# A change to a kernel

A Trainium2 kernel in raw Bass. Each change is traced through the code before it is run; then its result is given, and at the end why.

## The inputs

From the reference program:

~~~python
kernel_name = 'mk_adj_ffn_d2_adj_r2_713ed9'
~~~

The reference program's inputs, by name, type and shape:

~~~text
x: float32 [2048, 128]
adj: int32 [2048, 2048]
L0_gnn_W_gcn: float32 [127, 127]
L0_gnn_W_att: float32 [128, 128]
L0_gnn_a_att: float32 [256, 1]
L0_ffn_weight: float32 [128, 128]
L0_ffn_bias: float32 [128]
L1_gnn_W: float32 [128, 128]
L1_gnn_a: float32 [256, 1]
L1_ffn_Wq_pk: float32 [128, 1024]
L1_ffn_pk_keys: float32 [2, 128, 8, 64]
L1_ffn_Wq: float32 [128, 1024]
L1_ffn_keys_table: float32 [131072, 128]
L1_ffn_values_table: float32 [131072, 128]
L1_ffn_Wo: float32 [1024, 128]
~~~

## The kernel

This version passes the check below. Parts that the changes do not touch are left out, as marked.

~~~python
from contextlib import ExitStack
import concourse.bass as bass
from concourse import mybir
F32 = mybir.dt.float32
BF16 = mybir.dt.bfloat16
I32 = mybir.dt.int32
U32 = mybir.dt.uint32
ALU = mybir.AluOpType
ACT = mybir.ActivationFunctionType
X = mybir.AxisListType.X
P = 128
N = 2048
T = N // P
D = 128
G = 4
GT = T // G
GC = N // G
HEADS = 8
NKEY = 128
TOPK = 16
DK = D // 2
NKV = NKEY * NKEY
# ... lines 23 to 31 left out
LNS_EPS = 1e-8
ALPHA = 0.2
RING = 4
# ... lines 35 to 40 stand in the diff
GROUPS = [(0, 2), (2, 6), (6, 10), (10, 14), (14, 16)]
GROUP_AT = {21: 0, 47: 1, 62: 2}
QUERY_AT = {22: 0, 33: 1, 48: 2, 57: 3}
# ... lines 44 to 52 left out
STAIRS = [(0, 1, 16), (1, 1, 8), (2, 2, 5), (4, 4, 3), (8, 8, 1)]
NCAND = sum(n * w for _, n, w in STAIRS)
# ... lines 55 to 57 left out
    def one(self):
        self.n += 1
        return 1
def build(nc, x_d, adj_d, wg_d, watt_d, aatt_d, wffn_d, bffn_d, wgat_d, agat_d, wpkq_d, pkk_d, table_d, wo_d, out_d):
    with ExitStack() as ctx:
        def sb(name, shape, dt=F32):
            return ctx.enter_context(nc.sbuf_tensor(name, shape, dt))
        def sem(name):
            return ctx.enter_context(nc.semaphore(name))
        ps = ctx.enter_context(nc.psum_tensor("ps", [P, 8, 512], F32))
# ... lines 68 to 70 left out
        ring = sb("ring", [P, RING, TOPK, 2 * D])
# ... lines 72 to 84 left out
        maskb = ring[:, :, :, :].rearrange("p r k c -> p (r k c)").bitcast(BF16).rearrange("p (t n) -> p t n", t=T)
        ptg = work[:, 0:N].rearrange("p (s n) -> p s n", s=4)
        normed = ptg[:, 3, :].rearrange("p (t d) -> p t d", t=4)
        stagedf = staged[:, :, :].bitcast(F32)
        def prow_of(layer, t):
            s = t % ROW_SLOTS[layer]
            return prow[:, s, :] if s < 3 else stagedf[:, s - 3, :]
        kv = work[:, 0:2 * N].rearrange("p (t c) -> p t c", t=T)
        kT = work[:, 2 * N:3 * N]
        prob = work[:, 3 * N:5 * N].rearrange("p (s n) -> p s n", s=2)
        ident = sb("ident", [P, P])
        causal = sb("causal", [P, P])
        iota = sb("iota", [P, NCAND])
# ... lines 98 to 120 left out
        keyd = sb("keyd", [P, 2 * NKEY])
# ... lines 122 to 124 left out
        sim = sb("sim", [P, 2, 2 * NKEY])
        simr = sb("simr", [P, 2, NKEY])
        pos = sb("pos", [P, 2, TOPK], U32)
        half = sb("half", [P, 2, 2, TOPK])
        cand = sb("cand", [P, 2, NCAND])
        candr = sb("candr", [P, NCAND])
        best = sb("best", [P, 2, TOPK])
        bpos = sb("bpos", [P, TOPK], U32)
# ... lines 133 to 150 stand in the diff
        prec = sb("prec", [P, 4])
        oT = sb("oT", [P, P])
        in_w, in_wg, in_fold, in_adj = sem("in_w"), sem("in_wg"), sem("in_fold"), [sem(f"in_adj{i}") for i in range(3)]
        in_x = [sem(f"in_x{i}") for i in range(G)]
        fold_full, fold_sb, norm_ok = sem("fold_full"), sem("fold_sb"), sem("norm_ok")
        u_full, u_copied, squares_ok, elu_ok = sem("u_full"), sem("u_copied"), sem("squares_ok"), sem("elu_ok")
        s_raw, s2c_ok, factor_ok, bias_ok = sem("s_raw"), sem("s2c_ok"), sem("factor_ok"), sem("bias_ok")
        abs_full, sig_ok = sem("abs_full"), sem("sig_ok")
        const_pool = sem("const_pool")
        wg_zero, const_ok, sign_ok = sem("wg_zero"), sem("const_ok"), sem("sign_ok")
        staged_free, dve_done = sem("staged_free"), sem("dve_done")
        to_act, from_act = sem("to_act"), sem("from_act")
        rows_ready, tr_full, tr_sb = sem("rows_ready"), sem("tr_full"), sem("tr_sb")
        prep_sb = sem("prep_sb")
        abs_ready, sgn_full, sgn_sb = sem("abs_ready"), sem("sgn_full"), sem("sgn_sb")
        t_ready, wide_full, s2w_ok = sem("t_ready"), sem("wide_full"), sem("s2w_ok")
        p_ready, p_used, pt_full, pt_sb = sem("p_ready"), sem("p_used"), sem("pt_full"), sem("pt_sb")
        hp_full, hp_free, sums_ok = sem("hp_full"), sem("hp_free"), sem("sums_ok")
        h_full, h_sb, s2_full, s2_sb = sem("h_full"), sem("h_sb"), sem("s2_full"), sem("s2_sb")
        bank7_free, act_ln = sem("bank7_free"), sem("act_ln")
        head_in, head_used, wo_in, wo_used = sem("head_in"), sem("head_used"), sem("wo_in"), sem("wo_used")
        qp_full, qp_sb, sim_full, sim_sb, sim_free = sem("qp_full"), sem("qp_sb"), sem("sim_full"), sem("sim_sb"), sem("sim_free")
# ... lines 173 to 178 stand in the diff
        out_ready, out_done = sem("out_ready"), sem("out_done")
        block = ctx.enter_context(nc.Block())
        @block.sync
        def _(sp):
# ... lines 183 to 191 left out
            def load_head(h):
                sp.dma_start(wpkq[:, :], wpkq_d[h]).then_inc(head_in, 16)
                sp.dma_start(keyd[0:DK, 0:NKEY], pkk_d[h, 0:DK, :]).then_inc(head_in, 16)
                sp.dma_start(keyd[DK:2 * DK, NKEY:2 * NKEY], pkk_d[h, DK:2 * DK, :]).then_inc(head_in, 16)
# ... lines 196 to 198 left out
            with sp.Fori(1, HEADS) as h:
# ... lines 200 to 212 left out
        def _(pool):
            nc.gpsimd.memset(wg, 0.0).then_inc(wg_zero, 1)
            nc.gpsimd.memset(keyd[:, :], 0.0).then_inc(const_pool, 1)
            nc.gpsimd.memset(ident[:, :], 0.0).then_inc(const_pool, 1)
# ... lines 217 to 219 left out
            nc.gpsimd.affine_select(out=ident[:, :], in_=ident[:, :], compare_op=ALU.not_equal, fill=1.0,
# ... lines 221 to 223 left out
            nc.gpsimd.iota(iota[:, :], pattern=[[1, NCAND]], base=0, channel_multiplier=0,
# ... lines 225 to 227 left out
            for g in range(G):
                pool.wait_ge(norm_ok, G + g + 1)
                part = xs[:, g * GT:(g + 1) * GT, :]
                nc.gpsimd.tensor_tensor(part, part, bffn[:, :].unsqueeze(1).to_broadcast([P, GT, D]), ALU.add).then_inc(bias_ok, 1)
            def gather(t):
                pool.wait_ge(rows_full, 1)
                pool.sem_inc(rows_full, -1)
                pool.wait_ge(slot_free, 1)
                pool.sem_inc(slot_free, -1)
# ... lines 237 to 243 stand in the diff
                    gather(t)
        @block.vector
        def _(dve):
# ... lines 247 to 249 left out
            def bc(a, w):
                return a.unsqueeze(2).to_broadcast([P, T, w])
# ... lines 252 to 257 left out
            def variance(lo, hi):
# ... lines 259 to 262 left out
                v.tensor_scalar(S[0][:, lo:hi], mv[:, lo:hi, 1], LN_EPS, None, ALU.add).then_inc(to_act, 1)
            def inverse(lo, hi):
# ... lines 265 to 270 left out
                v.tensor_scalar(tmp, tmp, -0.5, 1.5, ALU.mult, ALU.add).then_inc(dve_done, c.one())
# ... lines 272 to 297 left out
            v.scalar_tensor_tensor(S[4], S[5], 1.0, S[6], ALU.add, ALU.mult).then_inc(dve_done, c.one())
# ... lines 299 to 301 left out
            v.tensor_scalar(wabs[:, :], wabs[:, :], LNS_EPS, None, ALU.add).then_inc(prep_sb, 1)
            dve.wait_ge(squares_ok, G)
            v.tensor_scalar(S[3], S[3], NORM2_MIN, None, ALU.max).then_inc(to_act, 1)
            def tangent_squares(g):
# ... lines 306 to 308 left out
                for i in range(GT):
                    t = g * GT + i
                    v.tensor_tensor_reduce(hB[:, t, 1:D], s2t[:, t, 1:D], s2t[:, t, 1:D], 1.0, 0.0,
                                           ALU.mult, ALU.add, S[10][:, t:t + 1]).then_inc(dve_done, c.one())
            tangent_squares(0)
            ask()
            v.tensor_tensor(S[9], S[5], S[8], ALU.add).then_inc(to_act, 1)
# ... lines 316 to 347 left out
            v.scalar_tensor_tensor(S[7], S[11], ARC_ROOT, S[6], ALU.max, ALU.add).then_inc(to_act, 1)
# ... lines 349 to 364 left out
            def masked(layer, t):
                col = slice(t, t + 1)
                if layer == 0:
# ... lines 368 to 371 left out
                    if t >= ROW_SLOTS[0]:
                        dve.wait_ge(p_used, 1)
                        dve.sem_inc(p_used, -1)
                    v.tensor_tensor_reduce(prow_of(0, t), s2b[:, :], maskb[:, t, :], 1.0, LOWEST,
                                           ALU.add, ALU.max, mrow[:, t:t + 1]).then_inc(dve_done, c.one())
                    dve.wait_ge(dve_done, c.n)
                    v.tensor_tensor(mq[:, col], mrow[:, col], s1[:, col], ALU.add).then_inc(dve_done, c.one())
# ... lines 379 to 387 left out
                row = prow_of(1, t)
                v.tensor_tensor_reduce(row, row, maskb[:, t, :], 1.0, LOWEST,
                                       ALU.add, ALU.max, mrow[:, col]).then_inc(dve_done, c.one())
                dve.wait_ge(dve_done, c.n)
                v.tensor_scalar(nb[:, col], mrow[:, col], -1.0, None, ALU.mult).then_inc(t_ready, 1)
                if t % RING == RING - 1:
                    dve.sem_inc(slot_free, 1)
            def lifted(t):
                if t >= ROW_SLOTS[1]:
                    dve.wait_ge(p_used, 1)
                    dve.sem_inc(p_used, -1)
                v.scalar_tensor_tensor(prow_of(1, t), s2w[:, :], lift[:, t:t + 1], s2b[:, :],
                                       ALU.add, ALU.max).then_inc(dve_done, c.one())
# ... lines 401 to 408 left out
            def rows_done(layer):
                dve.wait_ge(p_used, ROW_SLOTS[layer])
                dve.sem_inc(p_used, -ROW_SLOTS[layer])
# ... lines 412 to 414 left out
            def early_elu_out(g):
                cols = slice(g * GC, (g + 1) * GC)
                ask()
                v.scalar_tensor_tensor(uf[:, cols], hT[:, cols], -1.0, uf[:, cols], ALU.add, ALU.max).then_inc(elu_ok, 1)
# ... lines 419 to 435 left out
            def elu_in(g):
                lo, hi = GROUPS[g]
                part = u[:, lo:hi, :]
# ... lines 439 to 441 left out
                v.tensor_tensor(part, part, rinv[:, lo:hi].unsqueeze(2).to_broadcast([P, hi - lo, D]), ALU.mult).then_inc(dve_done, c.one())
                dve.wait_ge(dve_done, c.n)
                v.tensor_scalar(fin[:, 0:hi - lo, :], part, 0.0, None, ALU.min).then_inc(to_act, 1)
            def elu_out(g):
                lo, hi = GROUPS[g]
                part = fin[:, 0:hi - lo, :]
                ask()
                v.scalar_tensor_tensor(part, part, -1.0, u[:, lo:hi, :], ALU.add, ALU.max).then_inc(dve_done, c.one())
                dve.wait_ge(dve_done, c.n)
                v.tensor_tensor(xs[:, lo:hi, :], xs[:, lo:hi, :], part, ALU.add).then_inc(dve_done, c.one())
# ... lines 452 to 458 left out
                v.tensor_scalar(S[0][:, lo:hi], mv[:, lo:hi, 1], LN_EPS, None, ALU.add).then_inc(to_act, 1)
            def normal(g):
# ... lines 461 to 467 left out
                v.tensor_scalar(tmp, tmp, -0.5, 1.5, ALU.mult, ALU.add).then_inc(dve_done, c.one())
# ... lines 469 to 474 left out
            v.tensor_scalar(S[4], S[3], 1.0, None, ALU.add).then_inc(dve_done, c.one())
# ... lines 476 to 480 left out
            v.scalar_tensor_tensor(S[13], S[7], ARC_ROOT, S[6], ALU.max, ALU.add).then_inc(to_act, 1)
# ... lines 482 to 486 left out
            for g in range(G):
                four = slice(g * GT, (g + 1) * GT)
                v.tensor_tensor(xn[:, four, :], u[:, four, :],
                                S[15][:, four].unsqueeze(2).to_broadcast([P, GT, D]), ALU.mult).then_inc(to_act, 1)
            for g in range(G):
                four = slice(g * GT, (g + 1) * GT)
                ask()
                v.tensor_scalar(hB[:, four, :], xn[:, four, :], 0.5, 0.5, ALU.mult, ALU.add).then_inc(sig_ok, 1)
                if g >= 2:
                    dve.wait_ge(sig_ok, g + 1)
                    for t in range(g * GT, (g + 1) * GT):
                        v.tensor_tensor_reduce(u[:, t, 1:D], hB[:, t, 1:D], hB[:, t, 1:D], 1.0, 0.0,
                                               ALU.mult, ALU.add, S[3][:, t:t + 1]).then_inc(dve_done, c.one())
# ... lines 500 to 511 left out
            for t in range(T):
                v.scalar_tensor_tensor(xs[:, t, 1:D], hB[:, t, 1:D], S[10][:, t:t + 1], xs[:, t, 1:D],
                                       ALU.mult, ALU.add).then_inc(dve_done, c.one())
            ask()
            v.tensor_tensor(xs[:, :, 0], xs[:, :, 0], S[1], ALU.add).then_inc(dve_done, c.one())
# ... lines 517 to 525 left out
            for g in range(G):
                cols = slice(g * GC, (g + 1) * GC)
                dve.wait_ge(abs_full, g + 1)
                v.tensor_scalar(hT[:, cols], hT[:, cols], LNS_EPS, None, ALU.add).then_inc(abs_ready, 1)
            for g in range(G):
# ... lines 531 to 536 left out
                v.tensor_tensor(xsf[:, cols], xsf[:, cols], xnf[:, cols], ALU.add).then_inc(dve_done, c.one())
# ... lines 538 to 553 left out
            def settle():
                dve.wait_ge(dve_done, c.n)
            def find_start(t):
                s = t % 2
                dve.wait_ge(sim_sb, 1)
# ... lines 559 to 565 stand in the diff
                    one = sim[:, s, p * NKEY:(p + 1) * NKEY]
                    v.match_replace(simr[:, p, :], half[:, p, 0, 0:8], one, LOWEST)
                    v.max_index(pos[:, p, 0:8], half[:, p, 0, 0:8], one)
            def find_second(t):
                for p in range(2):
                    v.max(half[:, p, 0, 8:16], simr[:, p, :])
            def find_index(t):
                for p in range(2):
                    v.max_index(pos[:, p, 8:16], half[:, p, 0, 8:16], simr[:, p, :])
            def find_rows(t):
                v.tensor_copy(half[:, 0, 1, :], pos[:, 0, :])
                v.tensor_scalar(half[:, 1, 1, :], pos[:, 1, :], float(NKEY), hoff[:, 0:1], ALU.mult, ALU.add)
            def find_pairs(t):
                at = 0
                for i0, n, w in STAIRS:
                    out = cand[:, :, at:at + n * w].rearrange("p c (i j) -> p c i j", i=n)
                    first = half[:, 0, :, i0:i0 + n].unsqueeze(3).to_broadcast([P, 2, n, w])
                    second = half[:, 1, :, 0:w].unsqueeze(2).to_broadcast([P, 2, n, w])
                    v.tensor_tensor(out, first, second, ALU.add)
                    at += n * w
            def find_best(t):
                v.tensor_copy(cand_ps, cand[:, 1, :])
                v.max(best[:, t % 2, 0:8], cand[:, 0, :])
            def find_best_replace(t):
                v.match_replace(candr[:, :], best[:, t % 2, 0:8], cand[:, 0, :], LOWEST)
                v.max_index(bpos[:, 0:8], best[:, t % 2, 0:8], cand[:, 0, :])
                v.tensor_scalar(nbest[:, t % 2:t % 2 + 1], best[:, t % 2, 0:1], -1.0, None, ALU.mult)
            def find_best_second(t):
# ... lines 594 to 624 stand in the diff
                v.reduce_max(nmax[:, t % 2:t % 2 + 1],
                             ps[:, 4:8, :].rearrange("p b n -> p (b n)")[:, 0:(t + 1) * P], X,
                             negate=True).then_inc(nmax_full, 1)
            def add_out_1(t):
                dve.wait_ge(proj_full, 1)
                dve.sem_inc(proj_full, -1)
                v.reciprocal(prec[:, t % 4:t % 4 + 1], psum_row[:, t % 4:t % 4 + 1])
            def add_out_2(t):
                if t == T - 1:
# ... lines 634 to 764 stand in the diff
            lift_in(1)
            masked(1, 1)
# ... lines 767 to 776 left out
            find_halves(0)
            find_all(0)
            masked(1, 9)
            masked(1, 10)
            find_halves(1)
            find_all(1)
            weigh(0)
# ... lines 784 to 790 left out
            find_halves(2)
            find_all(2)
            weigh(1)
            elu_in(2)
            masked(1, 15)
            elu_out(2)
            find_halves(3)
# ... lines 798 to 832 stand in the diff
            dve.wait_ge(s_full, 1)
            dve.sem_inc(s_full, -1)
            v.reduce_max(npart[:, 1:2], ps[:, 7, :], X, negate=True)
            v.drain()
            v.tensor_tensor(nmax[:, 1:2], npart[:, 0:1], npart[:, 1:2], ALU.min).then_inc(nmax_full, 1)
            add_out_1(T - 2)
            v.drain()
            add_out_2(T - 2)
            add_out_1(T - 1)
            v.drain()
            v.scalar_tensor_tensor(xs[:, T - 1, :], ps[:, 1, P:2 * P], prec[:, 3:4], xs[:, T - 1, :],
                                   ALU.mult, ALU.add).then_inc(out_ready, 1)
        @block.scalar
        def _(act):
# ... lines 847 to 861 left out
            def turned(reader):
                for g in range(G):
                    act.wait_ge(tr_full, 1)
                    act.sem_inc(tr_full, -1)
                    s.activation(aT[:, g * GC:(g + 1) * GC], ps[:, g, :], ACT.Copy).then_inc(reader, 1)
# ... lines 867 to 892 left out
            def turned(g):
                act.wait_ge(tr_full, 1)
                act.sem_inc(tr_full, -1)
                s.activation(aT[:, g * GC:(g + 1) * GC], ps[:, g, :], ACT.Copy).then_inc(tr_sb, 1)
            def squares(g, of, out, to):
                for i in range(GT):
                    t = g * GT + i
                    ins = s.activation(to[:, t, 1:D], of(t), ACT.Square, accum_out=out[:, t:t + 1])
# ... lines 901 to 903 left out
            s.activation(fold[:, 0, :], ps[:, 4, 0:P], ACT.Copy).then_inc(fold_sb, 1)
            norm_roots()
            act.wait_ge(fold_full, 2)
            s.activation(wga, ps[:, 5, 0:P], ACT.Copy)
            s.activation(work[:, 2 * N + D:2 * N + 3 * D], ps[:, 5, P:3 * P], ACT.Copy).then_inc(fold_sb, 1)
            for g in range(G):
                turned(g)
                if g == 0:
                    act.wait_ge(fold_full, 3)
                    s.activation(w12[:, :, :].rearrange("p l k -> p (l k)"), ps[:, 6, 0:4], ACT.Copy).then_inc(fold_sb, 1)
# ... lines 914 to 932 left out
            for t in range(T):
                ins = s.activation(hB[:, t, :], ps[:, 4 + t // GT, t % GT * P:(t % GT + 1) * P], ACT.Copy, scale=S[9][:, t:t + 1])
                if t % GT == GT - 1:
                    ins.then_inc(h_sb, 1)
            def attend(layer):
                def turned_probs(n):
                    act.wait_ge(pt_full, 1)
                    act.sem_inc(pt_full, -1)
                    s.activation(ptg[:, n % 3, :], ps[:, TURN_BANKS[n % 3], :], ACT.Copy).then_inc(pt_sb, 1)
                def probs(t):
                    row = prow_of(layer, t)
                    act.wait_ge(t_ready, 1)
                    act.sem_inc(t_ready, -1)
                    s.activation(row, row, ACT.Exp, bias=nb[:, t:t + 1],
# ... lines 947 to 985 left out
            def summed(t):
                act.wait_ge(hp_full, 1)
                act.sem_inc(hp_full, -1)
                s.activation(u[:, t, :], ps[:, OUT_BANKS[1][t % len(OUT_BANKS[1])], 0:D], ACT.Copy).then_inc(sums_ok, 1)
# ... lines 990 to 1002 left out
            def group_out(g):
# ... lines 1004 to 1006 left out
                s.activation(aT[:, lo * P:hi * P], ps[:, 7, 0:(hi - lo) * P], ACT.Copy).then_inc(bank7_free, 1)
            def query_out():
                act.wait_ge(qp_full, 1)
                act.sem_inc(qp_full, -1)
                s.activation(qpk[:, :], ps[:, 7, 0:P], ACT.Copy).then_inc(qp_sb, 1)
            def sim_out(t):
                act.wait_ge(sim_full, 1)
                act.sem_inc(sim_full, -1)
                s.activation(sim[:, t % 2, :], ps[:, 7, 2 * P:4 * P], ACT.Copy).then_inc(sim_sb, 1)
                s.activation(qT[:, t % 8, :], ps[:, 7, P:2 * P], ACT.Copy, scale=QSCALE).then_inc(bank7_free, 1)
            def exp_best(t):
                act.wait_ge(best_ready, 1)
# ... lines 1019 to 1024 stand in the diff
                    early_exp(3)
                act.wait_ge(elu_ok, g + 1)
# ... lines 1027 to 1053 left out
            for w in range(G):
                act.wait_ge(wide_full, G + w + 1)
                s.activation(s2w[:, w * GC:(w + 1) * GC], s2b[:, w * GC:(w + 1) * GC], ACT.Copy, scale=ALPHA).then_inc(s2w_ok, 1)
            for g in range(G):
                act.wait_ge(h_full, 1)
                act.sem_inc(h_full, -1)
                s.activation(hBf[:, g * GC:(g + 1) * GC], ps[:, ROW_BANKS[g], :], ACT.Copy).then_inc(h_sb, 1)
# ... lines 1061 to 1066 stand in the diff
                rows_in(g)
                group_out(g)
            def project_out(t):
                act.wait_ge(qp_full, 1)
                act.sem_inc(qp_full, -1)
                s.activation(qpk[:, :], ps[:, 2, 0:P], ACT.Copy)
                s.activation(qT[:, t % 8, :], ps[:, 2, P:2 * P], ACT.Copy, scale=QSCALE).then_inc(qp_sb, 1)
# ... lines 1074 to 1077 left out
                s.activation(sim[:, t % 2, :], ps[:, 3, 0:2 * P], ACT.Copy).then_inc(sim_sb, 1)
            def softmax(t):
                act.wait_ge(nmax_full, 1)
                act.sem_inc(nmax_full, -1)
                L = (t + 1) * P
                s.activation(prob[:, t % 2, 0:L], ps[:, 4:8, :].rearrange("p b n -> p (b n)")[:, 0:L], ACT.Exp,
                             bias=nmax[:, t % 2:t % 2 + 1], accum_out=psum_row[:, t % 4:t % 4 + 1]).then_inc(prob_full, 1)
# ... lines 1085 to 1090 stand in the diff
                    act.sem_inc(pt_full, -1)
                    s.activation(pts[:, (parity + b) % 2, 0:n * P], ps[:, 2 + (parity + b) % 2, 0:n * P],
                                 ACT.Copy).then_inc(pt_sb, 1)
                act.wait_ge(ot_full, 1)
                act.sem_inc(ot_full, -1)
                s.activation(oT[:, :], ps[:, 1, 0:P], ACT.Copy).then_inc(ot_sb, 1)
            def key_out(t):
                act.wait_ge(kt_full, 1)
                act.sem_inc(kt_full, -1)
                s.activation(kT[:, t * P:(t + 1) * P], ps[:, 2, 0:P], ACT.Copy).then_inc(kt_sb, 1)
            def step(t, first, last):
                if not (last and t >= T - AHEAD + 1):
# ... lines 1103 to 1119 stand in the diff
                for t in range(T):
                    step(t, False, False)
            for t in range(T):
                step(t, False, True)
            softmax(T - 1)
            turned_out(T - 1, PARITY[T - 1])
        @block.tensor
        def _(pe):
            m = nc.tensor
            def turn(g, passes):
                pe.wait_ge(norm_ok, passes * G + g + 1)
                for i in range(GT):
                    ins = m.transpose(ps[:, g, i * P:(i + 1) * P], xn[:, g * GT + i, :], ident[:, :])
# ... lines 1133 to 1135 left out
            m.transpose(ps[:, 4, 0:P], wg, ident[:, :]).then_inc(fold_full, 1)
# ... lines 1137 to 1140 left out
            m.transpose(ps[:, 5, 2 * P:3 * P], wgat[:, :], ident[:, :]).then_inc(fold_full, 1)
# ... lines 1142 to 1165 left out
            def widen(g):
                for i in range(GT):
                    t = g * GT + i
                    ins = m.matmul(ps[:, WIDE_BANKS[g], i * P:(i + 1) * P], s2c[:, t:t + 1].to_broadcast([P, P]), ident[:, :],
# ... lines 1170 to 1180 left out
            def attend(layer):
                blocks = [(t, b) for t in range(T) for b in range(T // 4)]
                banks = len(OUT_BANKS[layer])
                def turn_probs(n):
# ... lines 1185 to 1188 left out
                    row = prow_of(layer, t)
                    for i in range(4):
                        j = 4 * b + i
                        ins = m.transpose(ps[:, TURN_BANKS[n % 3], i * P:(i + 1) * P], row[:, j * P:(j + 1) * P], ident[:, :])
                    ins.then_inc(pt_full, 1)
                def sum_probs(n):
# ... lines 1195 to 1203 left out
                    for i in range(4):
# ... lines 1205 to 1207 left out
                        if b == 1 and i == 0:
                            ins.then_inc(p_used, 1)
# ... lines 1210 to 1233 left out
            def group(g):
# ... lines 1235 to 1240 left out
                for i in range(hi - lo):
                    ins = m.transpose(ps[:, 7, i * P:(i + 1) * P], normed[:, i, :], ident[:, :])
# ... lines 1243 to 1274 left out
            def direct(g):
                pe.wait_ge(tr_sb, 1)
                pe.sem_inc(tr_sb, -1)
                m.matmul(ps[:, g, :], w12[:, 1, 1:2].to_broadcast([P, P]), aT[:, g * GC:(g + 1) * GC],
# ... lines 1279 to 1298 left out
                direct(g)
            own_terms(0)
            own_terms(1)
# ... lines 1302 to 1310 stand in the diff
            pe.sem_inc(bank7_free, -1)
            def project(t):
                if t == 0:
# ... lines 1314 to 1318 left out
                m.matmul(ps[:, 2, 0:P], wpkq[:, 0:D], cols, start=True, stop=True)
                m.matmul(ps[:, 2, P:2 * P], wpkq[:, D:2 * D], cols, start=True, stop=True).then_inc(qp_full, 1)
                pe.wait_ge(qp_sb, 1)
# ... lines 1322 to 1329 stand in the diff
                pe.sem_inc(kt_sb, -1)
                past_scores(t)
                own_scores(t)
# ... lines 1333 to 1337 left out
            def own_scores(t):
                own = ps[:, 4 + t // 4, t * P % 512:t * P % 512 + P]
                m.matmul(own, ident[:, :], causal[:, :], start=True, stop=False)
                m.matmul(own, qT[:, t % 8, :], kT[:, t * P:(t + 1) * P], start=False, stop=True).then_inc(s_full, 1)
# ... lines 1342 to 1348 stand in the diff
                        ins = m.transpose(ps[:, 2 + (parity + b) % 2, j % 4 * P:(j % 4 + 1) * P],
# ... lines 1350 to 1357 stand in the diff
                    pe.wait_ge(pt_sb, 1)
                    pe.sem_inc(pt_sb, -1)
                    for j in range(4 * b, min(4 * b + 4, t + 1)):
# ... lines 1361 to 1366 stand in the diff
                        own_scores(key)
                        turn_probs(b + 1)
                ins.then_inc(ot_full, 1)
                if t == 0:
                    pe.wait_ge(wo_in, 16)
                    pe.sem_inc(wo_in, -16)
# ... lines 1373 to 1404 stand in the diff
    import numpy as np
    import concourse.bacc as bacc
    from concourse.bass_utils import run_bass_kernel_spmd
    wpk = np.asarray(L1_ffn_Wq_pk).reshape(D, 2, HEADS, DK).transpose(2, 0, 1, 3).reshape(HEADS, D, 2 * DK)
    wq = np.asarray(L1_ffn_Wq).reshape(D, HEADS, D).transpose(1, 0, 2)
    arrays = {
# ... lines 1411 to 1419 left out
        "w_pkq": np.concatenate([wpk, wq], axis=2),
        "pk_keys": np.asarray(L1_ffn_pk_keys).transpose(2, 0, 3, 1).reshape(HEADS, 2 * DK, NKEY),
        "table": np.concatenate([np.asarray(L1_ffn_keys_table), np.asarray(L1_ffn_values_table)], axis=1),
        "w_o": np.asarray(L1_ffn_Wo).reshape(HEADS, D, D),
# ... lines 1424 to 1431 left out
~~~

## The check

Each version is built for the chip and then run in the instruction-level simulator with its race detector on. The run must end, and the outputs must be finite and agree with the reference within bounds. A version can fail by a data race, a semaphore race, a deadlock, NaN or inf, wrong values, a read of memory that it has not written, or a refusal by the build. The simulator fills memory that was never written with NaN and refuses most reads of bytes that still belong to an earlier tile.

## Change 1, to the kernel above

~~~diff
--- before.py
+++ after.py
@@ -35,6 +35,7 @@
 QUARTERS = 4
 QK = TOPK // QUARTERS
 AHEAD = 4
+ROWS = 2 * RING
 ROW_SLOTS = (3, 6)
 OUT_BANKS = ((0, 1, 5, 6), (1, 5, 6))
 TURN_BANKS = (2, 3, 4)
@@ -133,18 +134,20 @@
         bposf = sb("bposf", [P, TOPK])
         pick = sb("pick", [P, TOPK, NCAND])
         rowf = sb("rowf", [P, TOPK])
-        rows = sb("rows", [P, RING, TOPK], U32)
+        rows = sb("rows", [P, ROWS, TOPK], U32)
         nbest = sb("nbest", [P, 2])
         wexp = sb("wexp", [P, 2, TOPK])
         wsum = sb("wsum", [P, 2])
         wrec = sb("wrec", [P, 2])
         wgt = sb("wgt", [P, 4, TOPK])
         hoff = sb("hoff", [P, 1])
-        acc = sb("acc", [P, 2, 2 * D])
         fin = sb("fin", [P, 4, D])
-        acc_ps = ps[:, 0, 0:2 * D]
+        kv_ps, end_ps = ps[:, 1, 2 * D:4 * D], ps[:, 0, 0:2 * D]
         iota_ps = ps[:, 0, 2 * D:2 * D + NCAND]
-        cand_ps = ps[:, 0, 3 * D:3 * D + NCAND]
+        cand_ps = ps[:, 0, 2 * D + NCAND:2 * D + 2 * NCAND]
+        ident_ps = ps[:, 0, 3 * D:4 * D]
+        def diag(t):
+            return stagedf[:, 1 + t % 2, :].rearrange("p (k n) -> p k n", k=TOPK)
         nmax = sb("nmax", [P, 2])
         npart = sb("npart", [P, 2])
         psum_row = sb("psum_row", [P, 4])
@@ -173,6 +176,7 @@
         best_ready, wexp_ready, rows_full = sem("best_ready"), sem("wexp_ready"), sem("rows_full")
         gathered = [[sem(f"gathered{i}_{q}") for q in range(QUARTERS)] for i in range(RING)]
         slot_free, last_in = sem("slot_free"), sem("last_in")
+        diag_ready, sum_full = sem("diag_ready"), sem("sum_full")
         kv_full, kt_full, kt_sb = sem("kv_full"), sem("kt_full"), sem("kt_sb")
         s_full, nmax_full, prob_full = sem("s_full"), sem("nmax_full"), sem("prob_full")
         ot_full, ot_sb, proj_full, bank1_free = sem("ot_full"), sem("ot_sb"), sem("proj_full"), sem("bank1_free")
@@ -237,7 +241,7 @@
                 for k in range(TOPK):
                     nc.gpsimd.indirect_dma_start(
                         ring[:, t % RING, k, :], None, table_d,
-                        bass.IndirectOffsetOnAxis(ap=rows[:, t % RING, k:k + 1], axis=0),
+                        bass.IndirectOffsetOnAxis(ap=rows[:, t % ROWS, k:k + 1], axis=0),
                     ).then_inc(last_in if t == T - 1 and k == TOPK - 1 else gathered[t % RING][k // QK], 16)
             with pool.Fori(0, HEADS):
                 for t in range(T):
@@ -559,7 +563,7 @@
                 dve.sem_inc(sim_sb, -1)
                 dve.sem_inc(sim_free, 1)
                 v.max(half[:, 0, 0, 0:8], sim[:, s, 0:NKEY])
-                v.max(half[:, 1, 0, 0:8], sim[:, s, NKEY:2 * NKEY]).then_inc(dve_done, c.one())
+                v.max(half[:, 1, 0, 0:8], sim[:, s, NKEY:2 * NKEY])
             def find_replace(t):
                 s = t % 2
                 for p in range(2):
@@ -594,31 +598,28 @@
                 v.max(best[:, t % 2, 8:16], candr[:, :]).then_inc(best_ready, 1)
             def find_best_index(t):
                 v.tensor_copy(bposf[:, 0:8], bpos[:, 0:8])
-                v.max_index(bpos[:, 8:16], best[:, t % 2, 8:16], candr[:, :]).then_inc(dve_done, c.one())
+                v.max_index(bpos[:, 8:16], best[:, t % 2, 8:16], candr[:, :])
             def look_up_1(t):
-                v.tensor_copy(bposf[:, 8:16], bpos[:, 8:16]).then_inc(dve_done, c.one())
+                v.tensor_copy(bposf[:, 8:16], bpos[:, 8:16])
             def look_up_2(t):
                 v.tensor_tensor(pick[:, :, :], bposf[:, :].unsqueeze(2).to_broadcast([P, TOPK, NCAND]),
-                                iota_ps.unsqueeze(1).to_broadcast([P, TOPK, NCAND]), ALU.is_equal).then_inc(dve_done, c.one())
+                                iota_ps.unsqueeze(1).to_broadcast([P, TOPK, NCAND]), ALU.is_equal)
             def look_up_3(t):
                 v.tensor_tensor(pick[:, :, :], pick[:, :, :],
-                                cand_ps.unsqueeze(1).to_broadcast([P, TOPK, NCAND]), ALU.mult).then_inc(dve_done, c.one())
+                                cand_ps.unsqueeze(1).to_broadcast([P, TOPK, NCAND]), ALU.mult)
             def look_up_4(t):
-                v.tensor_reduce(rowf[:, :], pick[:, :, :], X, ALU.add).then_inc(dve_done, c.one())
+                v.tensor_reduce(rowf[:, :], pick[:, :, :], X, ALU.add)
             def look_up_5(t):
-                v.tensor_copy(rows[:, t % RING, :], rowf[:, :]).then_inc(rows_full, 1)
+                v.tensor_copy(rows[:, t % ROWS, :], rowf[:, :]).then_inc(rows_full, 1)
             def weigh_1(t):
                 dve.wait_ge(wexp_ready, 1)
                 dve.sem_inc(wexp_ready, -1)
                 v.reciprocal(wrec[:, t % 2:t % 2 + 1], wsum[:, t % 2:t % 2 + 1])
             def weigh_2(t):
                 v.tensor_scalar(wgt[:, t % 4, :], wexp[:, t % 2, :], wrec[:, t % 2:t % 2 + 1], None, ALU.mult)
-            def sum_rows(t, k):
-                row, w = ring[:, t % RING, k, :], wgt[:, t % 4, k:k + 1]
-                if k == 0:
-                    return v.tensor_scalar(acc_ps, row, w, None, ALU.mult)
-                out = acc_ps if k < TOPK - 1 else kv[:, t, :] if t > 0 else acc[:, 0, :]
-                return v.scalar_tensor_tensor(out, row, w, acc_ps, ALU.mult, ALU.add)
+            def spread(t):
+                v.tensor_tensor(diag(t), ident_ps.unsqueeze(1).to_broadcast([P, TOPK, P]),
+                                wgt[:, t % 4, :].unsqueeze(2).to_broadcast([P, TOPK, P]), ALU.mult).then_inc(diag_ready, 1)
             def score_max(t):
                 dve.wait_ge(s_full, 1)
                 dve.sem_inc(s_full, -1)
@@ -634,131 +635,62 @@
                     dve.sem_inc(wo_used, 1)
                 v.scalar_tensor_tensor(xs[:, t, :], ps[:, 1, P:2 * P], prec[:, t % 4:t % 4 + 1], xs[:, t, :],
                                        ALU.mult, ALU.add).then_inc(bank1_free, 1)
-            def landed(h, t, q):
-                per = [16 * (QK - (q == QUARTERS - 1 and s == T - 1)) for s in range(t % RING, T, RING)]
-                dve.wait_ge(gathered[t % RING][q], h * sum(per) + sum(per[:t // RING + 1]))
-            def sum_even(t, k):
-                sum_rows(t, k).then_inc(dve_done, c.one())
-            def sum_odd(t, k):
-                settle()
-                sum_rows(t, k).then_inc(dve_done, c.one())
-                settle()
             def find_halves(t):
                 find_start(t)
                 if t == 0:
                     v.tensor_copy(iota_ps, iota[:, :])
-                settle()
+                    v.tensor_copy(ident_ps, ident[:, :])
+                v.drain()
                 for f in (find_replace, find_second, find_index):
                     f(t)
                     v.drain()
             def find_all(t):
-                for f in (find_rows, find_pairs, find_best, find_best_replace, find_best_second):
+                for f in (find_rows, find_pairs, find_best, find_best_replace, find_best_second,
+                          find_best_index, look_up_1, look_up_2, look_up_3, look_up_4):
                     f(t)
                     v.drain()
-                for f in (find_best_index, look_up_1, look_up_2, look_up_3, look_up_4):
-                    f(t)
-                    settle()
                 look_up_5(t)
-            def step(h, t, first, last):
+            def step(t, first, last):
                 a = (t + AHEAD) % T
-                find = not (last and t >= T - AHEAD)
-                prev = not (first and t == 0)
+                begun = not (first and t == 0)
+                find = begun and not (last and t >= T - AHEAD)
                 out = not (first and t < 2)
-                weigh = not (last and t >= T - AHEAD + 1)
+                weigh = begun and not (last and t >= T - AHEAD + 1)
                 if t == T - AHEAD and find:
                     v.tensor_scalar(hoff[:, :], hoff[:, :], float(NKV), None, ALU.add)
                 if find:
                     find_start(a)
-                settle()
-                if last and t == T - 1:
-                    score_max(t - 1)
-                landed(h, t, 0)
-                sum_even(t, 0)
+                if out:
+                    add_out_1((t - 2) % T)
+                v.drain()
                 if find:
                     find_replace(a)
                 if out:
-                    add_out_1((t - 2) % T)
-                if t == 1:
-                    v.tensor_copy(kv[:, 0, :], acc[:, 0, :]).then_inc(kv_full, 1)
-                sum_odd(t, 1)
-                sum_even(t, 2)
-                if out:
                     add_out_2((t - 2) % T)
+                v.drain()
                 if find:
                     find_second(a)
-                if prev and (t - 1) % T < 8:
+                if begun:
                     score_max((t - 1) % T)
-                sum_odd(t, 3)
-                landed(h, t, 1)
-                sum_even(t, 4)
+                if not (last and t == T - 1):
+                    spread((t + 1) % T)
+                v.drain()
                 if find:
                     find_index(a)
-                if prev and (t - 1) % T >= 8 and not (last and t == T - 1):
-                    score_max((t - 1) % T)
-                sum_odd(t, 5)
-                sum_even(t, 6)
-                if find:
-                    find_rows(a)
                 if weigh:
                     weigh_1((t + AHEAD - 1) % T)
-                sum_odd(t, 7)
-                landed(h, t, 2)
-                sum_even(t, 8)
-                if find:
-                    find_pairs(a)
+                v.drain()
                 if weigh:
                     weigh_2((t + AHEAD - 1) % T)
-                sum_odd(t, 9)
-                sum_even(t, 10)
                 if find:
-                    find_best(a)
-                sum_odd(t, 11)
-                landed(h, t, 3)
-                sum_even(t, 12)
-                if find:
-                    find_best_replace(a)
-                sum_odd(t, 13)
-                sum_even(t, 14)
-                if find:
-                    find_best_second(a)
-                if t == T - 1:
-                    dve.wait_ge(last_in, h * 16 + 16)
-                settle()
-                if t == 0:
-                    sum_rows(t, TOPK - 1).then_inc(dve_done, c.one())
-                    settle()
-                else:
-                    sum_rows(t, TOPK - 1).then_inc(kv_full, 1)
+                    find_all(a)
+                if last and t == T - 1:
                     v.drain()
-                dve.sem_inc(slot_free, 1)
-                if find:
-                    find_best_index(a)
-                    settle()
-                    look_up_1(a)
-                    settle()
-                    look_up_2(a)
-                    settle()
-                    look_up_3(a)
-                    settle()
-                    look_up_4(a)
-                    settle()
-                    look_up_5(a)
-                if last and t == T - 1:
-                    settle()
                     dve.sem_inc(out_ready, 1)
             def weigh(t):
                 weigh_1(t)
                 v.drain()
                 weigh_2(t)
-            def sum_half(t, part):
-                for k in range(8 * part, 8 * part + 8):
-                    if k % QK == 0:
-                        landed(0, t, k // QK)
-                    settle()
-                    sum_rows(t, k).then_inc(dve_done, c.one())
-                settle()
-                if part == 1:
-                    dve.sem_inc(slot_free, 1)
             dve.sem_inc(sim_free, 1)
             dve.sem_inc(bank1_free, 1)
             masked(1, 0)
@@ -798,35 +730,28 @@
             normal(2)
             elu_in(3)
             find_all(3)
+            dve.wait_ge(p_used, 1)
+            dve.sem_inc(p_used, -1)
+            spread(0)
+            weigh(2)
+            find_halves(4)
             elu_out(3)
-            sum_half(0, 0)
+            find_all(4)
             normal(3)
             elu_in(4)
-            weigh(2)
             elu_out(4)
-            sum_half(0, 1)
             normal(4)
-            rows_done(1)
-            find_halves(4)
-            find_all(4)
-            settle()
-            dve.sem_inc(dve_done, -c.n)
-            c.n = 0
+            dve.wait_ge(p_used, ROW_SLOTS[1] - 1)
+            dve.sem_inc(p_used, -(ROW_SLOTS[1] - 1))
             weigh(AHEAD - 1)
-            settle()
-            for t in range(1, T):
-                step(0, t, True, False)
-            settle()
-            dve.sem_inc(dve_done, -c.n)
-            c.n = 0
-            with dve.Fori(1, HEADS - 1) as h:
+            v.drain()
+            for t in range(T):
+                step(t, True, False)
+            with dve.Fori(1, HEADS - 1):
                 for t in range(T):
-                    step(h, t, False, False)
-                settle()
-                dve.sem_inc(dve_done, -c.n)
-                c.n = 0
+                    step(t, False, False)
             for t in range(T):
-                step(HEADS - 1, t, False, True)
+                step(t, False, True)
             dve.wait_ge(s_full, 1)
             dve.sem_inc(s_full, -1)
             v.reduce_max(npart[:, 0:1], ps[:, 4:7, :].rearrange("p b n -> p (b n)"), X, negate=True)
@@ -1019,6 +944,11 @@
                 act.sem_inc(best_ready, -1)
                 s.activation(wexp[:, t % 2, :], best[:, t % 2, :], ACT.Exp, bias=nbest[:, t % 2:t % 2 + 1],
                              accum_out=wsum[:, t % 2:t % 2 + 1]).then_inc(wexp_ready, 1)
+            def kv_out(t, of=kv_ps):
+                act.wait_ge(sum_full, 1)
+                act.sem_inc(sum_full, -1)
+                act.sem_inc(slot_free, 1)
+                s.activation(kv[:, t, :], of, ACT.Copy).then_inc(kv_full, 1)
             attend(0)
             for g in range(G):
                 if g == 3:
@@ -1061,6 +991,7 @@
             attend(1)
             query_out()
             sim_out(AHEAD)
+            kv_out(0)
             for g in (3, 4):
                 elu_exp(g)
                 norm_root(*GROUPS[g])
@@ -1085,6 +1016,7 @@
             def turned_out(t, parity, key=None):
                 for b in range(t // 4 + 1):
                     if key and b == 2:
+                        kv_out(key, end_ps)
                         key_out(key)
                     n = min(4, t + 1 - 4 * b)
                     act.wait_ge(pt_full, 1)
@@ -1103,17 +1035,20 @@
                     exp_best((t + AHEAD - 1) % T)
                 if not (last and t >= T - AHEAD - 1):
                     project_out((t + AHEAD + 1) % T)
-                if t == 1:
-                    key_out(0)
                 if last and t == T - 1:
                     softmax(t - 1)
                     turned_out(t - 1, PARITY[t - 1], t)
                     return
-                if not (first and t == 0):
-                    softmax((t - 1) % T)
-                    turned_out((t - 1) % T, PARITY[(t - 1) % T])
+                if first and t == 0:
+                    key_out(0)
+                    return
+                softmax((t - 1) % T)
                 if t > 0:
-                    key_out(t)
+                    kv_out(t)
+                turned_out((t - 1) % T, PARITY[(t - 1) % T])
+                if t == 0:
+                    kv_out(0)
+                key_out(t)
             for t in range(T):
                 step(t, True, False)
             with act.Fori(1, HEADS - 1):
@@ -1302,9 +1237,32 @@
             for g in range(G):
                 rows_out(g)
             operands_ready()
+            def landed(h, t, q):
+                per = [16 * (QK - (q == QUARTERS - 1 and s == T - 1)) for s in range(t % RING, T, RING)]
+                pe.wait_ge(gathered[t % RING][q], h * sum(per) + sum(per[:t // RING + 1]))
+            def bank1():
+                pe.wait_ge(bank1_free, 1)
+                pe.sem_inc(bank1_free, -1)
+            def kv_copied():
+                pe.wait_ge(kv_full, 1)
+                pe.sem_inc(kv_full, -1)
+            def sums(h, t, quarters, to=kv_ps):
+                for q in quarters:
+                    if q == 0:
+                        pe.wait_ge(diag_ready, 1)
+                        pe.sem_inc(diag_ready, -1)
+                    landed(h, t, q)
+                    for k in range(q * QK, (q + 1) * QK):
+                        if t == T - 1 and k == TOPK - 1:
+                            pe.wait_ge(last_in, h * 16 + 16)
+                        ins = m.matmul(to, diag(t)[:, k, :], ring[:, t % RING, k, :], start=(k == 0), stop=(k == TOPK - 1))
+                    if q == QUARTERS - 1:
+                        ins.then_inc(sum_full, 1)
             attend(1)
             query(AHEAD)
             similar()
+            bank1()
+            sums(0, 0, range(QUARTERS))
             group(3)
             group(4)
             pe.wait_ge(bank7_free, 1)
@@ -1322,8 +1280,6 @@
                 pe.sem_inc(qp_sb, -1)
                 m.matmul(ps[:, 3, 0:2 * P], qpk[:, :], keyd[:, :], start=True, stop=True).then_inc(sim_full, 1)
             def turn_keys(t):
-                pe.wait_ge(kv_full, 1)
-                pe.sem_inc(kv_full, -1)
                 m.transpose(ps[:, 2, 0:P], kv[:, t, 0:D], ident[:, :]).then_inc(kt_full, 1)
             def scores(t):
                 pe.wait_ge(kt_sb, 1)
@@ -1342,7 +1298,7 @@
             def exponentials():
                 pe.wait_ge(prob_full, 1)
                 pe.sem_inc(prob_full, -1)
-            def values(t, parity, key=None):
+            def values(t, parity, bank_free, key=None):
                 last = t // 4
                 def turn_probs(b):
                     for j in range(4 * b, min(4 * b + 4, t + 1)):
@@ -1350,8 +1306,7 @@
                                           prob[:, t % 2, j * P:(j + 1) * P], ident[:, :])
                     ins.then_inc(pt_full, 1)
                 turn_probs(0)
-                pe.wait_ge(bank1_free, 1)
-                pe.sem_inc(bank1_free, -1)
+                bank_free()
                 for b in range(last + 1):
                     if b < last and not (key and b == 1):
                         turn_probs(b + 1)
@@ -1361,6 +1316,8 @@
                         ins = m.matmul(ps[:, 1, 0:P], kv[:, j, D:2 * D], pts[:, (parity + b) % 2, j % 4 * P:(j % 4 + 1) * P],
                                        start=(j == 0), stop=(j == t))
                     if key and b == 1:
+                        sums(HEADS - 1, key, (QUARTERS - 1,), end_ps)
+                        kv_copied()
                         turn_keys(key)
                         pe.wait_ge(kt_sb, 1)
                         pe.sem_inc(kt_sb, -1)
@@ -1373,32 +1330,44 @@
                 pe.wait_ge(ot_sb, 1)
                 pe.sem_inc(ot_sb, -1)
                 m.matmul(ps[:, 1, P:2 * P], oT[:, :], wo[:, :], start=True, stop=True).then_inc(proj_full, 1)
-            def step(t, first, last):
+            def step(h, t, first, last):
                 if not (last and t >= T - AHEAD - 1):
                     project((t + AHEAD + 1) % T)
-                if t == 1:
+                if first and t == 0:
+                    kv_copied()
                     turn_keys(0)
                     scores(0)
-                if not (first and t == 0):
+                    return
+                if last and t == T - 1:
+                    sums(h, t, (0,), end_ps)
                     exponentials()
-                if last and t == T - 1:
                     past_scores(t).then_inc(s_full, 1)
-                    values(t - 1, PARITY[t - 1], t)
+                    sums(h, t, (1, 2), end_ps)
+                    values(t - 1, PARITY[t - 1], bank1, t)
                     return
-                if not (first and t == 0):
-                    values((t - 1) % T, PARITY[(t - 1) % T])
-                if t > 0:
-                    turn_keys(t)
-                    scores(t)
+                if t == 0:
+                    exponentials()
+                    values(T - 1, PARITY[T - 1], bank1)
+                    bank1()
+                    sums(h, 0, range(QUARTERS))
+                    kv_copied()
+                else:
+                    if t > 1:
+                        bank1()
+                    sums(h, t, range(QUARTERS))
+                    exponentials()
+                    values(t - 1, PARITY[t - 1], kv_copied)
+                turn_keys(t)
+                scores(t)
             for t in range(T):
-                step(t, True, False)
-            with pe.Fori(1, HEADS - 1):
+                step(0, t, True, False)
+            with pe.Fori(1, HEADS - 1) as h:
                 for t in range(T):
-                    step(t, False, False)
+                    step(h, t, False, False)
             for t in range(T):
-                step(t, False, True)
+                step(HEADS - 1, t, False, True)
             exponentials()
-            values(T - 1, PARITY[T - 1])
+            values(T - 1, PARITY[T - 1], bank1)
 PARITY = [sum(s // 4 + 1 for s in range(t)) % 2 for t in range(T)]
 def kernel(x, adj, L0_gnn_W_gcn, L0_gnn_W_att, L0_gnn_a_att, L0_ffn_weight, L0_ffn_bias, L1_gnn_W, L1_gnn_a,
            L1_ffn_Wq_pk, L1_ffn_pk_keys, L1_ffn_Wq, L1_ffn_keys_table, L1_ffn_values_table, L1_ffn_Wo):
~~~

### Trace

1. Hunks in order.
- Constants: `ROWS = 8`; `rows` grows to 8 slots; `acc` goes; `kv_ps` (bank 1, 256:512), `end_ps` (bank 0, 0:256), `ident_ps` (bank 0, 384:512) and `diag(t)` in `stagedf` slots 1 and 2 arrive; `cand_ps` moves.
- New semaphores `diag_ready` and `sum_full`; the pool reads `rows[:, t % ROWS]`.
- Vector: `dve_done` leaves the finder, drains replace it, `sum_rows` becomes `spread`, `step` is rewritten, and the prologue is reordered.
- Scalar: `kv_out` is added, with calls before the group loop and inside `step` and `turned_out`.
- Tensor: `landed`, `sums`, `bank1` and `kv_copied` are added; `values` takes its bank wait as an argument.

2. Shapes. NCAND is 16+8+10+12+8 = 54. In bank 0 iota is 256:310, cand 310:364, ident 384:512 and `end_ps` 0:256, all disjoint. `diag` views 2048 fp32 as 16 × 128. Each matmul has a 128 × 128 diagonal stationary operand and 256 moving columns, within one bank. `spread` has one PSUM input and one SBUF input, which VectorE may take. SBUF gains 256 B and loses 2048 B.

3. Does `spread(0)` overwrite a probability row still in use? It writes `stagedf[:, 1]`, layer-1 row slot 4, held last by row 10. `lifted` consumed `p_used` for t = 6..15, ten counts, rows 0..9. The new `dve.wait_ge(p_used, 1)` is the eleventh, row 10. `spread(1)` writes slot 5 (row 11) after the remaining five counts. The balance is 16, and the slots are free.

4. Later `diag` reuse: `spread(t+1)` in step t overwrites tile t-1's slot. Just before it stands `score_max((t - 1) % T)`, whose `s_full` comes from scores issued after `sums(t-1)`. Matmuls complete in program order, so the read has ended. At t = 0 of a later head the same line covers tile 15.

5. `rows` reuse. `look_up_5(a)`, a = t+4, replaces tile t-4. `s_full` of t-1 implies PE passed `landed` for t-4, so that gather had finished. Four slots would have met tile t, with no order; eight closes it.

6. Gather counts. For slot 3, quarter 3, `per` is 64, 64, 64, 48, and tile 15's final DMA goes to `last_in`, awaited before k = 15 at `h * 16 + 16`. The next gather into a slot needs `slot_free`, so no later completion fills an earlier wait. Can the two sources of `slot_free` mix? VectorE gives four, the last at mask 15; ScalarE's first follows `sum_full`, which follows `diag_ready`, which follows mask 15. They are ordered.

7. Bank 1 at the prologue. The first `bank1()` is met by VectorE's early increment, which says nothing of attention's last output: tile 15 uses `OUT_BANKS[1][0]`, bank 1. Could `sums(0, 0, ...)` collide with ScalarE's `summed(15)`? PE first runs `query(AHEAD)` and `similar()`; ScalarE produces `qp_sb` in `query_out()`, after `attend(1)` on a FIFO engine. The wait in `similar` and the place of `summed(15)` are left out, but the bank 7 operand `qpk` needs that wait. No fault is shown.

8. Bank 1 in steady state. Steps t > 1 take `bank1()`, given by `add_out_2(t-2)`, before `sums(t)`. `kv_out(t)` reads the bank; `values(t-1, ..., kv_copied)` waits for that copy before writing 0:128. At t = 0 of later heads there are two `bank1()` waits, for outputs 14 and 15. At t = 1 none is needed, since `kv_copied()` at t = 0 was the last access. Counts: initial 1 for the prologue, outputs 0..13 for steps 2..15, then 14 and 15. At the end `values(14, bank1)` takes 13 and the last takes 14. They balance, and no `start=True` lands within an open bank 1 group.

9. Tile 15 of the last head. `end_ps` shares bank 0 with VectorE's constants. `sums(..., (0,), end_ps)` waits `diag_ready(15)`, from the last `spread`, which is also VectorE's last use of bank 0 (finds stop at step 11). The open bank 0 group is interleaved with other banks only. PE at b == 1: last quarter, `kv_copied`, `turn_keys`, `kt_sb`. ScalarE at b == 2: `kv_out(key, end_ps)`, `key_out`. The sequences match.

10. Cycle in the prologue? ScalarE's `kv_out(0)` precedes `elu_exp(3)`. It needs `spread(0)`, which VectorE issues after `elu_in(3)` and before any `ask()` for group 3. `weigh(2)` needs `exp_best(2)`; the printed code after `attend(1)` first calls `exp_best` for tile 3, so 0..2 lie inside `attend(1)`, lines left out. `find_halves(4)` needs `sim_out(AHEAD)`, before `kv_out(0)`. No cycle.

11. Cycle in steps? VectorE step t needs output t-2 and scores t-1, both from PE step t-1. PE step t-1 needs `spread(t-1)` (VectorE step t-2) and output t-3 (start of VectorE step t-1). At t = 0 PE needs output 15, which VectorE releases in step 1 after `find_start(5)`, whose projection PE issued first. It advances.

12. `kv[:, 0]` is now written earlier, over `work[:, 0:256]`, part of `ptg` slot 0. Attention's matmuls precede `sum_full`; groups 3 and 4 use `normed`, columns 1536:2048. Other aliases of `work` are left out. At later heads `kv_out(0)` follows `values(15)`.

13. `best` and `wexp`: `weigh(2)` precedes `find_all(4)`, so `best` slot 0 has been read. In steps, `weigh_1(t+3)` precedes `find_all(t+4)`. `wgt[(t+1) % 4]` and `wgt[(t+3) % 4]` differ. Same-engine chains (`find_start`, replace, second, index, rows, `weigh_1`, `weigh_2`, `add_out_1`, `add_out_2`) each have a `v.drain()` between, as the find chain had before.

14. Removed waits: VectorE's `landed` moved to PE; `kv_full` left `turn_keys`, but each path now takes `kv_copied` first. `ident` is read by VectorE long after PE results made with it. Values: diagonal times row, accumulated in fp32, equals the old weighted sum.

15. Forecast: pass. The riskiest new access is PE's write to bank 1 in `sums(0, 0, ...)` next to the attention output copy; ScalarE's `query_out()` after `attend(1)`, awaited through `qp_sb`, closes it. The remaining doubt lies in omitted aliases of `work` and `staged`.

Verdict before the run: it passes the check (chance of passing: 83 in 100).

### Result

The version passed the check. It also gave the right result on a Trainium2 chip.

## Why change 1 passed

A near version failed with a data race:

~~~text
PsumBankConflict: PSUM bank conflict (core 0): PE WRITE(ps) and the earlier DVE READ(ps) both use PSUM bank 0, partitions 0-31, and nothing orders them: the earlier instruction is DVE instruction #737 and engine PE is only synchronized with DVE instructions through #727.
Prior Instruction I-2283 : DVE TensorTensor out=[dt.float32@staged_set+2048:[[6144, 128], [1, 2048]]] in=[dt.float32@ps_set+384:[[4096, 128], [0, 16], [1, 128]], dt.float32@wgt_set+32:[[64, 128], [1, 16], [0, 128]]] op=AluOpType.mult  update:S[diag_ready]++1
[cut]
~~~

From that version to this one (the hunks that bear on the fault; 5 others are left out):

~~~diff
--- before.py
+++ after.py
@@ -143,5 +143,5 @@
         hoff = sb("hoff", [P, 1])
         fin = sb("fin", [P, 4, D])
-        kv_ps = ps[:, 0, 0:2 * D]
+        kv_ps, end_ps = ps[:, 1, 2 * D:4 * D], ps[:, 0, 0:2 * D]
         iota_ps = ps[:, 0, 2 * D:2 * D + NCAND]
         cand_ps = ps[:, 0, 2 * D + NCAND:2 * D + 2 * NCAND]
@@ -1040,8 +1040,13 @@
                     turned_out(t - 1, PARITY[t - 1], t)
                     return
-                if not (first and t == 0):
-                    softmax((t - 1) % T)
-                    turned_out((t - 1) % T, PARITY[(t - 1) % T])
+                if first and t == 0:
+                    key_out(0)
+                    return
+                softmax((t - 1) % T)
+                if t > 0:
                     kv_out(t)
+                turned_out((t - 1) % T, PARITY[(t - 1) % T])
+                if t == 0:
+                    kv_out(0)
                 key_out(t)
             for t in range(T):
@@ -1236,5 +1241,11 @@
                 per = [16 * (QK - (q == QUARTERS - 1 and s == T - 1)) for s in range(t % RING, T, RING)]
                 pe.wait_ge(gathered[t % RING][q], h * sum(per) + sum(per[:t // RING + 1]))
-            def sums(h, t, quarters):
+            def bank1():
+                pe.wait_ge(bank1_free, 1)
+                pe.sem_inc(bank1_free, -1)
+            def kv_copied():
+                pe.wait_ge(kv_full, 1)
+                pe.sem_inc(kv_full, -1)
+            def sums(h, t, quarters, to=kv_ps):
                 for q in quarters:
                     if q == 0:
@@ -1245,5 +1256,5 @@
                         if t == T - 1 and k == TOPK - 1:
                             pe.wait_ge(last_in, h * 16 + 16)
-                        ins = m.matmul(kv_ps, diag(t)[:, k, :], ring[:, t % RING, k, :], start=(k == 0), stop=(k == TOPK - 1))
+                        ins = m.matmul(to, diag(t)[:, k, :], ring[:, t % RING, k, :], start=(k == 0), stop=(k == TOPK - 1))
                     if q == QUARTERS - 1:
                         ins.then_inc(sum_full, 1)
@@ -1251,4 +1262,5 @@
             query(AHEAD)
             similar()
+            bank1()
             sums(0, 0, range(QUARTERS))
             group(3)
@@ -1297,6 +1307,5 @@
                     ins.then_inc(pt_full, 1)
                 turn_probs(0)
-                pe.wait_ge(bank1_free, 1)
-                pe.sem_inc(bank1_free, -1)
+                bank_free()
                 for b in range(last + 1):
                     if b < last and not (key and b == 1):
@@ -1308,5 +1317,6 @@
                                        start=(j == 0), stop=(j == t))
                     if key and b == 1:
-                        sums(HEADS - 1, key, (QUARTERS - 1,))
+                        sums(HEADS - 1, key, (QUARTERS - 1,), end_ps)
+                        kv_copied()
                         turn_keys(key)
                         pe.wait_ge(kt_sb, 1)
@@ -1325,16 +1335,27 @@
                     project((t + AHEAD + 1) % T)
                 if first and t == 0:
+                    kv_copied()
                     turn_keys(0)
                     scores(0)
                     return
-                sums(h, t, (0,))
-                exponentials()
                 if last and t == T - 1:
+                    sums(h, t, (0,), end_ps)
+                    exponentials()
                     past_scores(t).then_inc(s_full, 1)
-                    sums(h, t, (1, 2))
-                    values(t - 1, PARITY[t - 1], t)
+                    sums(h, t, (1, 2), end_ps)
+                    values(t - 1, PARITY[t - 1], bank1, t)
                     return
-                values((t - 1) % T, PARITY[(t - 1) % T])
-                sums(h, t, (1, 2, 3))
+                if t == 0:
+                    exponentials()
+                    values(T - 1, PARITY[T - 1], bank1)
+                    bank1()
+                    sums(h, 0, range(QUARTERS))
+                    kv_copied()
+                else:
+                    if t > 1:
+                        bank1()
+                    sums(h, t, range(QUARTERS))
+                    exponentials()
+                    values(t - 1, PARITY[t - 1], kv_copied)
                 turn_keys(t)
                 scores(t)
~~~

The rule comes from the Trainium skill's PSUM page: two engines must not use one bank × quadrant at the same time, even at disjoint columns. The near version put the sums in `ps[:, 0, 0:2 * D]`. Bank 0 also holds the Vector engine's `iota_ps`, `cand_ps` and `ident_ps`.

The message names a PE write against a DVE read with output `staged_set+2048` and inputs `ps_set+384` and `wgt_set+32`. That is a `spread` of a tile congruent to 2 mod 4. Likely it is `spread(2)`, issued in step 1, racing `sums` of tile 1. PE had waited only for the earlier `diag_ready`, which does not cover the next `spread`.

This version puts `kv_ps` in `ps[:, 1, 2 * D:4 * D]`. In bank 1 each handover has a wait:
- `bank1()` follows the Vector engine's read of the projection.
- `kv_copied()` follows the Scalar engine's copy, before `values` writes 0:128.

PE uses bank 0 for these sums only through `end_ps`, for tile 15 of the last head. Its `diag_ready` wait there covers `spread(15)`. The last find ran in step 11, so `spread(15)` is the Vector engine's last bank 0 access.

The first `bank1()` is met by the early increment. Attention row 15 also lands in bank 1 (15 % 3 = 0), so order there comes from `query_out()` after `attend(1)`, through `qp_sb`.

The trace in hindsight. The forecast was right. Steps 8 and 9 decided it: the bank 1 handovers balance, and `end_ps` is written only after the last `spread`. Step 2's disjoint columns alone would not do, as the near version shows.

Step 13 has a false aside, "as the find chain had before": in the old `step`, the finds were mostly separated by `settle()`, called directly or inside `sum_odd`, with one `v.drain()` before `find_best_index(a)` at t > 0; the prologue's find chain had drains. The new drains are in place all the same.

Step 3 rests on left-out attention lines, since `p_used` is raised at `b == 1`. Steps 7 and 10 rest on the left-out `similar` and `attend(1)` bodies, and step 12 on omitted aliases of `work`. The pass settles these doubts for the simulator, and the chip's result was right too.

To carry over. When an accumulation moves to PE, list every engine that reads or writes its PSUM bank, not just its columns. Then check that PE waits for the latest such access, including work issued ahead for the next tile.
